# A change to a kernel

A Trainium2 kernel in raw Bass. Each change is traced through the code before it is run; then its result is given, and at the end why.

## The inputs

From the reference program:

~~~python
kernel_name = 'mk_seq_preln_d1_jaxref_r4_102af7'
~~~

The reference program's inputs, by name, type and shape:

~~~text
L0_attn_x: float32 [8, 512, 256]
L0_attn_qkv_w: float32 [768, 256]
L0_attn_out_w: float32 [256, 256]
L0_ffn_w1_w: float32 [1024, 256]
L0_ffn_w1_s: float32 [1024]
L0_ffn_w2_w: float32 [1024, 256]
L0_ffn_w2_s: float32 [1024]
L0_ffn_h1_w: float32 [1024, 1024]
L0_ffn_h1_s: float32 [1024]
L0_ffn_h2_w: float32 [1024, 1024]
L0_ffn_h2_s: float32 [1024]
L0_ffn_w3_w: float32 [256, 1024]
L0_ffn_w3_s: float32 [256]
~~~

## The kernel

This version passes the check below. Parts that the changes do not touch are left out, as marked.

~~~python
import concourse.bass as bass
from concourse import mybir
# ... lines 3 to 8 stand in the diff
ACT = mybir.ActivationFunctionType
AX = mybir.AxisListType
P = 128
NB, SEQ, EMB = 8, 512, 256
HEADS, HD = 16, 16
HID = 1024
NT = SEQ // P
NF = EMB // P
NH = HID // P
HPT = P // HD
NGLOB = 4
SCALE = HD ** -0.5
LN_EPS = 1e-5
FAR_OFF = 3.0e38
UH = 4
# ... lines 24 to 32 stand in the diff
PAIRS = HEADS // 2
SPLIT_SCALE = (-SCALE, 1.0)
SAVES = 2
T_LAG, PV_LAG = 2, 3
HALVES = 2 * UNITS
GATED = 2 * NH
DEEP = 2 * NH
HALF = SEQ // 2
STEPS = UNITS + NT
SLOTS, SLOT = NH, HID
# ... lines 43 to 49 left out
SHIFT, KNOWN = 3, UNITS
MASKED_RING = 4
DOWN_BANKS = (2, 3, 0, 1)
# ... lines 53 to 61 stand in the diff
    if value > 0:
        engine.wait_ge(semaphore, value)
def layer_kernel(nc, x, qkvT, outT, ffn_w, ffn_s, s3row, rope, mask, small, out):
# ... lines 65 to 71 left out
    W_DN = W_H2 + NH * HID
    def chunk_of_weights(n):
        if n < DN_AT:
            layer, m = divmod(n, NH)
            at = (W_H1, W_H2)[layer]
# ... lines 77 to 83 left out
    with ctx:
        def sem(name):
            return ctx.enter_context(nc.semaphore(name))
# ... lines 87 to 90 left out
        def sb(name, shape, dt=F32, at=None):
            size = 4
            for n in shape[1:]:
                size *= n
            if at is None:
                at = used[0]
                used[0] = (at + size + 31) // 32 * 32
                assert used[0] <= base + arena_bytes, (name, used[0] - base, arena_bytes)
            return nc.alloc_sbuf_tensor_at(name, shape, dt, offset=at)
# ... lines 100 to 121 left out
        Sm = sb("Sm", [P, SM_RING, UH, COLS])
        PT = sb("PT", [P, 2, 2, UH, P])
# ... lines 124 to 136 left out
        v_even = sb("v_even", [P, NT, EMB])
        v_odd = sb("v_odd", [P, NT, EMB])
        split = sb("split", [P, 4, SEQ], F32R)
        inv_sum = sb("inv_sum", [P, EMB])
        rinv_wide = sb("rinv_wide", [P, HEADS, HD])
        Vg = sb("Vg", [HEADS * NGLOB, EMB])
# ... lines 143 to 153 stand in the diff
        bn1 = sb("bn1", [P, NT, 6])
        mv1 = sb("mv1", [P, NT, 2])
# ... lines 156 to 158 left out
        mv2 = sb("mv2", [P, NT, 2])
# ... lines 160 to 169 left out
        msk = sb("msk", [P, 2, KEYS])
        consts = sb("consts", [P, small.shape[1]])
        vg_mask = sb("vg_mask", [HEADS * NGLOB, HEADS])
        at = 0
        ident = consts[:, at:at + P]
        at += P
        headmask = consts[:, at:at + HPT]
# ... lines 177 to 185 stand in the diff
            return MISC if b else bank[FIRST_QK_BANKS[n]]
        def q_of(b):
            return q if b else q_first
        def k_of(b):
            return k if b else k_first
# ... lines 191 to 197 left out
        msk_loaded = sem("msk_loaded")
# ... lines 199 to 227 left out
        xnT_done = sem("xnT_done")
        qk_done = sem("qk_done")
        cos_done = sem("cos_done")
        rot_done = sem("rot_done")
        sin_done = sem("sin_done")
        rope_done = sem("rope_done")
# ... lines 234 to 236 left out
        g_done = sem("g_done")
        gs_kept = sem("gs_kept")
        gmin_done = sem("gmin_done")
# ... lines 240 to 242 left out
        v_kept = sem("v_kept")
# ... lines 244 to 247 left out
        vg_kept = sem("vg_kept")
        gs_placed = sem("gs_placed")
        s_done = sem("s_done")
        s_free = sem("s_free")
        exp_done = sem("exp_done")
        rinv_done = sem("rinv_done")
# ... lines 254 to 261 stand in the diff
        glob_kept = sem("glob_kept")
        pv_done = sem("pv_done")
        pv_kept = sem("pv_kept")
        o_done = sem("o_done")
        x1_added = sem("x1_added")
# ... lines 267 to 296 left out
        def _(sp):
# ... lines 298 to 425 left out
            sp.wait_ge(y_stored, 16 * NT * NB)
        @block.tensor
        def _(pe):
            def misc_free(r, name):
# ... lines 430 to 439 left out
                if before is None:
                    return
# ... lines 442 to 449 stand in the diff
                b = r + 2
                misc_free(r, f"t{half}")
                for t in (2 * half, 2 * half + 1):
                    pe.wait_ge(xn1_done, NT * b + t + 1)
                    for f in range(NF):
                        mm = nc.tensor.transpose(MISC[:, f * 2 * P + t % 2 * P:f * 2 * P + (t % 2 + 1) * P],
                                                 x_in[:, t, f * P:(f + 1) * P], ident)
                mm.then_inc(ln1_turned, 1)
            def qk_projection(r, n):
# ... lines 459 to 461 left out
                if n == 0:
                    pe.wait_ge(xnT_done, NF * (b + 1))
                col = kind * EMB + f * P
                for kk in range(NF):
                    mm = nc.tensor.matmul(qk_bank(b, n)[:, :], qkv_w[:, kk, col:col + P], xnT[:, kk, :],
                                          start=(kk == 0), stop=(kk == NF - 1))
                mm.then_inc(qk_done, 1)
            def global_scores(r):
                b = r + 2
                misc_free(r, "gs")
# ... lines 472 to 482 stand in the diff
                for t in tiles:
                    if b == 1:
# ... lines 485 to 491 stand in the diff
                        mm = nc.tensor.matmul(v_bank(b, t), xnT[:, kk, t * P:(t + 1) * P],
                                              qkv_w[:, kk, 2 * EMB:3 * EMB], start=(kk == 0), stop=(kk == NF - 1))
                    mm.then_inc(v_done, 1)
            def values_of_first(r):
# ... lines 496 to 498 left out
                for kk in range(NF):
                    mm = nc.tensor.matmul(MISC[0:HEADS * NGLOB, 0:EMB],
                                          xnG[:, kk, :, :].rearrange("p h j -> p (h j)"),
                                          qkv_w[:, kk, 2 * EMB:3 * EMB], start=(kk == 0), stop=(kk == NF - 1))
                mm.then_inc(vg_done, 1)
            def scores(a, n):
# ... lines 505 to 511 left out
                if a == 0:
                    pe.wait_ge(q_masked, n + 1)
                    if g % 2 == 0 and i == 0:
                        pe.wait_ge(rope_done, g + 2)
                if n:
                    pe.wait_ge(s_free, HALVES * a + 2 * n)
                elif a:
                    pe.wait_ge(mul_done, GATED * a - 2)
                lo = 0 if i else P
                for half in range(2):
                    for c2 in range(2):
                        pair = g * UH // 2 + c2
                        keys = slice(i * P + lo - P, (i + 1) * P)
                        if a:
                            lhsT, rhs = Qs[:, pair, half, :], Ks[:, pair, keys]
                        else:
                            lhsT, rhs = q_masks[:, n % MASKED_RING, 2 * c2 + half, :], k_first[:, g // 2, keys]
# ... lines 529 to 554 stand in the diff
                i, g = n // GROUPS, n % GROUPS
                f = g * UH // HPT
                pe.wait_ge(cur_kept, UNITS * a + n + 1)
                if i:
                    pe.wait_ge(prev_kept, LATER * a + n - GROUPS + 1)
                if g == 0:
                    wait(pe, pv_kept, NT * a + i)
                if a == 0 and n == 0:
                    pe.wait_ge(rot_done, 2 * NF)
                out = bank[7][:, f * P:(f + 1) * P]
                v = (v_even, v_odd)[g % 2]
                for side in ((1, 0) if i else (1,)):
                    for c in range(UH):
# ... lines 568 to 579 stand in the diff
                    pe.wait_ge(rinv_spread, NT * a + i + 1)
                    for f in range(NF):
                        mm = nc.tensor.transpose(
                            bank[7][:, EMB + f * P:EMB + (f + 1) * P],
                            rinv_wide[:, f * HPT:(f + 1) * HPT, :].rearrange("p h d -> p (h d)"), ident)
                mm.then_inc(pv_done, 1)
            def out_projection(r, i):
# ... lines 587 to 591 left out
                for f in range(NF):
                    mm = nc.tensor.matmul(MISC[:, 0:EMB], featT[:, f, i * P:(i + 1) * P], out_w[:, f, :],
                                          start=(f == 0), stop=(f == NF - 1))
                mm.then_inc(o_done, 1)
# ... lines 596 to 662 left out
            def down_tile(r, t, general):
# ... lines 664 to 673 left out
                for kk in range(NH):
# ... lines 675 to 677 left out
                    for part, h in enumerate((a_hi, a_lo)):
# ... lines 679 to 681 left out
                        mm = nc.tensor.matmul(bank[DOWN_BANKS[t]][:, 0:EMB], lhsT,
                                              rhs.bitcast(F32) if general else rhs,
                                              start=(kk == 0 and part == 0), stop=(kk == NH - 1 and part == 1))
                mm.then_inc(down_done, 1)
            def step(r, n, general):
                nq = n if r >= 0 else n - SHIFT
                a, with_a, with_q, with_f = r + 1, has_a(r), has_q(r), r >= 0
                t = n - T_LAG
                if with_a and n < UNITS:
                    scores(a, n)
# ... lines 692 to 702 stand in the diff
                    for u in (n - PV_LAG - 1, n - PV_LAG):
                        if 0 <= u < UNITS:
                            weighted_values(a, u)
                if with_a and n == UNITS + 2:
# ... lines 707 to 710 left out
                    down_tile(r, n - DEEP, general)
# ... lines 712 to 718 stand in the diff
                    qk_projection(r, nq - QK_STEP)
                if with_q and nq == GS_STEP:
                    global_scores(r)
# ... lines 722 to 729 stand in the diff
                    if r == -1 and n >= UNITS:
# ... lines 731 to 767 left out
        def _(act):
            def keep_xnT(r, half):
                act.wait_ge(ln1_turned, NF * (r + 2) + half + 1)
                nc.scalar.copy(xnT[:, :, half * HALF:(half + 1) * HALF],
                               MISC[:, :].rearrange("p (f q) -> p f q", f=NF)).then_inc(xnT_done, 1)
            def split_hi(r, n):
                b, f, kind = r + 2, n // 2, n % 2
                act.wait_ge(rope_done, 2 * NF * b + n + 1)
                wait(act, split_saved[1 - f][kind], 16 * SAVES * (b - 1 + f))
                nc.scalar.activation(split[:, 2 * kind, :], (q, k)[kind][:, f, :], ACT.Copy,
                                     scale=SPLIT_SCALE[kind]).then_inc(qkhi_done, 1)
            def keep_v(r):
                b = r + 2
                if b:
                    act.wait_ge(pv_done, UNITS * b)
                else:
                    act.wait_ge(v_zeroed, 2)
                for t in range(NT):
                    act.wait_ge(v_done, NT * b + (t | 1 if b == 1 else t) + 1)
                    for unit, v in enumerate((v_even, v_odd)):
                        half = lambda tile: tile.rearrange("p (c u d) -> p c u d", u=2, d=HD)[:, :, unit, :]
# ... lines 789 to 814 stand in the diff
                sums, full, hi = ((b_sum, b_act, b_hi), (a_sum, a_act, a_hi))[layer]
                act.wait_ge(sum_kept, DEEP * r + NH * layer + m1)
                nc.scalar.activation(full[:, m0:m1, :], sums[:, m0:m1, :], ACT.Gelu)
                nc.scalar.activation(hi[:, m0:m1, :], sums[:, m0:m1, :], ACT.Gelu).then_inc(gelu_done, 1)
            def keep_x2hi(a, i):
                act.wait_ge(ln2_turned, NT * a + i + 1)
                nc.scalar.copy(x2_hi[:, :, i * P:(i + 1) * P],
                               MISC[:, 0:EMB].rearrange("p (f q) -> p f q", f=NF)).then_inc(x2hi_done, 1)
# ... lines 823 to 839 left out
            def gated(r):
                def up_hi(s):
# ... lines 842 to 844 left out
                    nc.scalar.copy(a_hi[:, m, cols], a_act[:, m, cols]).then_inc(uphi_done, 1)
                for s in range(GATED):
# ... lines 847 to 849 left out
                    nc.scalar.activation(silu[:, s % 4, :], bank[DOWN_BANKS[s % 4]][:, 0:HALF], ACT.Silu,
                                         scale=scales[:, 0, s % NH:s % NH + 1]).then_inc(silu_done, 1)
# ... lines 852 to 856 left out
            def beside_attention(r):
                a, with_a, with_q, with_f = r + 1, has_a(r), has_q(r), r >= 0
                for n in range(STEPS):
                    nq = n if r >= 0 else n - SHIFT
                    if with_q and nq - 1 in LN1_STEPS:
                        keep_xnT(r, nq - 1 - LN1_STEPS[0])
                    if with_q and 0 <= nq - QK_STEP - 2 < 2 * NF:
                        split_hi(r, nq - QK_STEP - 2)
# ... lines 865 to 872 stand in the diff
                            keep_prev(a, n - T_LAG)
# ... lines 874 to 880 stand in the diff
                        gelu(r, n // NH, 0)
# ... lines 882 to 912 left out
        def _(dve):
# ... lines 914 to 923 left out
            def rotary(b, n):
                dst = (q_of, k_of)[n % 2](b)[:, n // 2, :]
                dve.wait_ge(qk_done, 2 * NF * b + n + 1)
                if n >= 2:
                    dve.wait_ge(rope_done, 2 * NF * b + n - 1)
                nc.vector.tensor_tensor(dst, qk_bank(b, n)[:, :], cos_sin[:, 0, :], ALU.mult).then_inc(cos_done, 1)
                nc.vector.stream_shuffle(rot[:, n % 2, :], qk_bank(b, n)[:, :], [p ^ 1 for p in range(32)])\
                    .then_inc(rot_done, 1)
                if b == 0:
                    dve.wait_ge(rot_done, n + 1)
# ... lines 934 to 941 left out
            def global_keys(b):
                dve.wait_ge(rope_done, 2 * NF * (b + 1))
                nc.vector.tensor_tensor(
                    Kg[:, :, :, :], k_of(b)[:, :, 0:NGLOB].unsqueeze(2).broadcast_to([P, NF, HPT, NGLOB]),
                    headmask.unsqueeze(1).unsqueeze(3).broadcast_to([P, NF, HPT, NGLOB]), ALU.mult).then_inc(kg_done, 1)
# ... lines 947 to 958 stand in the diff
            def keep_vg(b):
# ... lines 960 to 962 left out
                nc.vector.tensor_tensor(
                    Vg[:, :].rearrange("p (h d) -> p h d", d=HD),
                    MISC[0:HEADS * NGLOB, 0:EMB].rearrange("p (h d) -> p h d", d=HD),
# ... lines 966 to 987 stand in the diff
                dve.wait_ge(exp_done, UNITS * a + GROUPS * (i + 1))
# ... lines 989 to 997 stand in the diff
                nc.vector.tensor_copy(inv_sum[:, :], bank[7][:, EMB:2 * EMB]).then_inc(inv_done, 1)
                dve.wait_ge(inv_done, NT * a + i + 1)
                nc.vector.tensor_tensor(featT[:, :, i * P:(i + 1) * P],
                                        bank[7][:, 0:EMB].rearrange("p (f q) -> p f q", f=NF),
                                        inv_sum[:, :].rearrange("p (f q) -> p f q", f=NF), ALU.mult)\
                    .then_inc(pv_kept, 1)
            def residual(a, i):
# ... lines 1005 to 1007 left out
                nc.vector.tensor_tensor(x1[:, i, :], x1[:, i, :], MISC[:, 0:EMB], ALU.add).then_inc(x1_added, 1)
                dve.wait_ge(x1_added, NT * a + i + 1)
                nc.vector.bn_stats(bn2[:, i, :], x1[:, i, :]).then_inc(bn2_done, 1)
                dve.wait_ge(bn2_done, NT * a + i + 1)
# ... lines 1012 to 1017 stand in the diff
                dve.wait_ge(x2hi_done, NT * a + i + 1)
                nc.vector.tensor_tensor(
                    x2_lo[:, :, i * P:(i + 1) * P], MISC[:, 0:EMB].rearrange("p (f q) -> p f q", f=NF),
                    x2_hi[:, :, i * P:(i + 1) * P].bitcast(F32), ALU.subtract).then_inc(x2lo_done, 1)
            def keep_sum(r, n):
                layer, m = n // NH, n % NH
                dve.wait_ge(deep_done, DEEP * r + n + 1)
                nc.vector.tensor_scalar((b_sum, a_sum)[layer][:, m, :], bank[n % 2][:, :],
                                        scales[:, 2 + layer, m:m + 1], None, ALU.mult).then_inc(sum_kept, 1)
            def finish_y(r, t):
                ps = bank[DOWN_BANKS[t]][:, 0:EMB]
                dve.wait_ge(down_done, NT * r + t + 1)
                nc.vector.tensor_tensor(ps, ps, s3[:, :], ALU.mult).then_inc(down_scaled, 1)
# ... lines 1031 to 1033 left out
                nc.vector.tensor_tensor(y_acc[:, t, :], y_acc[:, t, :], ps, ALU.add).then_inc(y_done, 1)
            def look_at_late(j):
                if j == 1:
                    dve.wait_ge(h2_staged[0], 16)
                else:
                    dve.wait_ge(late_seen, j - 1)
                    if j % 2 == 0:
# ... lines 1041 to 1046 stand in the diff
            def no_low_bits():
                dve.wait_ge(low_added, 1)
                nc.vector.tensor_scalar(exact_int[:, :], bank[0][0:1, 0:1], 0.0, None, ALU.is_ge).then_inc(low_ready, 1)
            def gated(r):
                for s in range(GATED):
                    half, m = s // NH, s % NH
# ... lines 1053 to 1055 left out
                    nc.vector.scalar_tensor_tensor(a_act[:, m, half * HALF:(half + 1) * HALF],
                                                   bank[DOWN_BANKS[s % 4]][:, HALF:SEQ], scales[:, 1, m:m + 1],
                                                   silu[:, s % 4, :], ALU.mult, ALU.mult).then_inc(mul_done, 1)
                    if s == 4:
                        keep_x2lo(r, NT - 1)
            def beside_attention(r):
                a, b, with_a, with_q, with_f = r + 1, r + 2, has_a(r), has_q(r), r >= 0
                for n in range(STEPS):
# ... lines 1064 to 1093 left out
                    if with_q:
# ... lines 1095 to 1100 left out
                        if 0 <= nq - QK_STEP - 2 < 2 * NF:
                            split_lo(b, nq - QK_STEP - 2)
                        if nq == KG_STEP:
# ... lines 1104 to 1109 stand in the diff
                        keep_global_scores(0)
                        take_global_min(0)
# ... lines 1112 to 1128 left out
            nc.vector.tensor_reduce(vg_mask[:, :], ident[0:HEADS * NGLOB, 0:HEADS * NGLOB]
                                    .rearrange("p (h j) -> p h j", j=NGLOB), AX.X, ALU.add).then_inc(mask_made, 1)
# ... lines 1131 to 1140 left out
        def _(pool):
# ... lines 1142 to 1149 left out
            def spread_first(b):
                pool.wait_ge(xnT_done, NF * b + 1)
                wait(pool, vg_done, b)
                nc.gpsimd.tensor_copy(xnG[:, :, :, :], xnT[:, :, 0:NGLOB].unsqueeze(2).broadcast_to([P, NF, HEADS, NGLOB]))\
                    .then_inc(xg_done, 1)
            def rotary(b, n):
                dst = (q_of, k_of)[n % 2](b)[:, n // 2, :]
                if b:
                    pool.wait_ge(rot_done, 2 * NF * b + n + 1)
# ... lines 1159 to 1162 left out
                nc.gpsimd.tensor_tensor(dst, dst, rot[:, n % 2, :], ALU.add).then_inc(rope_done, 1)
            def mask_queries(n):
                i, g = n // GROUPS, n % GROUPS
                pool.wait_ge(rope_done, 2 * (g // 2) + 1)
                if n >= MASKED_RING:
                    pool.wait_ge(s_done, 2 * (n - MASKED_RING) + 2)
                nc.gpsimd.tensor_tensor(
                    q_masks[:, n % MASKED_RING, :, :], q_first[:, g // 2, i * P:(i + 1) * P].unsqueeze(1).broadcast_to([P, UH, P]),
# ... lines 1171 to 1178 stand in the diff
                pool.wait_ge(rinv_done, NT * a + i + 1)
                wait(pool, pv_done, UNITS * a + GROUPS * i)
                nc.gpsimd.tensor_copy(rinv_wide[:, :, :], rinv[:, :].unsqueeze(2).broadcast_to([P, HEADS, HD]))\
# ... lines 1182 to 1202 stand in the diff
                pool.wait_ge(rstd2_done, NT * a + i + 1)
# ... lines 1204 to 1209 stand in the diff
                if slot in UP_SLOTS:
                    pool.wait_ge(up_staged, 16)
# ... lines 1212 to 1218 left out
            def deep_lo(r, layer, part):
                hi, lo, full = ((b_hi, b_lo, b_act), (a_hi, a_lo, a_act))[layer]
# ... lines 1221 to 1232 left out
            def beside_attention(r):
                a, b, with_a, with_q, with_f = r + 1, r + 2, has_a(r), has_q(r), r >= 0
                for n in range(STEPS):
                    nq = n if r >= 0 else n - SHIFT
# ... lines 1237 to 1244 left out
                    if r == -1 and n in (2, 4, 6, 8):
                        place_weights(UP_SLOTS[n // 2 - 1])
# ... lines 1247 to 1255 stand in the diff
                            ln2(a, i)
                            if r >= 0 and i < 2:
# ... lines 1258 to 1264 left out
                    if with_q and 0 <= nq - QK_STEP - 1 < 2 * NF:
                        rotary(b, nq - QK_STEP - 1)
                    if with_f and n % NH == 5 and n < 2 * NH:
# ... lines 1268 to 1281 stand in the diff
                nc.gpsimd.memset(Qs[rows, :, half, :].bitcast(F32), 0.0).then_inc(q_zeroed, 1)
            pool.wait_ge(q_zeroed, 2)
            pool.wait_ge(consts_loaded, 16)
            ln1(0)
# ... lines 1286 to 1296 stand in the diff
                beside_attention(r)
def rope_tables(np):
    inv_freq = (np.float32(1.0) / np.float32(10000.0)
                ** (np.arange(0, HD, 2, dtype=np.float32) / np.float32(HD))).astype(np.float32)
# ... lines 1301 to 1308 left out
    before, own = np.where(kj >= qi, 0.0, FAR_OFF), np.where(kj <= qi, 0.0, FAR_OFF)
# ... lines 1310 to 1312 left out
    headmask = np.where(rows[:, None] // HD == np.arange(HPT)[None, :], -SCALE, 0.0).astype(np.float32)
    minus_half = np.full((P, 1), -0.5, np.float32)
    pick = np.zeros((P, UH * NGLOB), np.float32)
# ... lines 1316 to 1350 left out
~~~

## The check

Each version is built for the chip and then run in the instruction-level simulator with its race detector on. The run must end, and the outputs must be finite and agree with the reference within bounds. A version can fail by a data race, a semaphore race, a deadlock, NaN or inf, wrong values, a read of memory that it has not written, or a refusal by the build. The simulator fills memory that was never written with NaN and refuses most reads of bytes that still belong to an earlier tile.

## Change 1, to the kernel above

~~~diff
--- before.py
+++ after.py
@@ -3,6 +3,7 @@
 from contextlib import ExitStack
 F32 = mybir.dt.float32
 F32R = mybir.dt.float32r
+U32 = mybir.dt.uint32
 U16 = mybir.dt.uint16
 I32 = mybir.dt.int32
 ALU = mybir.AluOpType
@@ -24,9 +25,9 @@
 UNITS = NT * HEADS // UH
 GROUPS = HEADS // UH
 LATER = UNITS - GROUPS
-FAR = UNITS - 2 * GROUPS
 KEYS = 2 * P
-COLS = KEYS + NGLOB
+MORE = NGLOB + 1
+COLS = P + MORE
 SM_RING = 3
 STAT_RING = 4
 PARTS = 4
@@ -53,9 +54,9 @@
 FIRST_QK_BANKS = (0, 1, 7, 6)
 GELU_TILES = ((0, 4), (4, 6), (6, 7), (7, 8))
 BEFORE = ("t0", "t1", "gs", "vg")
-ROUND = ("t0", "t1", "qk0", "qk1", "qk2", "qk3", "o0", "gs", "o1", "pg0", "o2", "n0", "pg1", "n1", "n2", "o3",
+ROUND = ("t0", "t1", "qk0", "qk1", "qk2", "qk3", "o0", "pg0", "gs", "o1", "pg1", "o2", "n0", "pg2", "n1", "n2", "o3",
          "vg", "n3")
-OPENING = ("t0", "t1", "qk0", "qk1", "o0", "qk2", "qk3", "o1", "gs", "pg0", "o2", "n0", "pg1", "n1", "n2", "o3",
+OPENING = ("t0", "t1", "qk0", "qk1", "o0", "qk2", "qk3", "pg0", "o1", "gs", "pg1", "o2", "n0", "pg2", "n1", "n2", "o3",
            "vg", "n3")
 LN1_STEPS, QK_STEP, KG_STEP, GS_STEP = (1, 2), 3, 8, 10
 def wait(engine, semaphore, value):
@@ -143,11 +144,15 @@
         xnG = sb("xnG", [P, NF, HEADS, NGLOB])
         PgT = sb("PgT", [HEADS * NGLOB, P])
         Kg = sb("Kg", [P, NF, HPT, NGLOB])
-        Pg = sb("Pg", [P, 2, NF, UH, 2, NGLOB])
-        Gs = sb("Gs", [P, 2, HEADS, NGLOB])
-        Gs_next = sb("Gs_next", [P, 2, HEADS, NGLOB])
-        gmin = sb("gmin", [P, 2, HEADS])
-        gmin_next = sb("gmin_next", [P, 2, HEADS])
+        Pg = sb("Pg", [P, NT - 1, NF, UH, 2, NGLOB])
+        Gs = sb("Gs", [P, NT - 1, HEADS, MORE])
+        Gs_next = sb("Gs_next", [P, NT - 1, HEADS, MORE])
+        gmin = sb("gmin", [P, NT - 1, HEADS])
+        gmin_next = sb("gmin_next", [P, NT - 1, HEADS])
+        back_qk = sb("back_qk", [P, NF, SEQ - P])
+        back_pv = sb("back_pv", [P, 2, NF, UH, 2, HD])
+        back_mask = sb("back_mask", [P, NT - 1, HEADS])
+        turned_prev = sb("turned_prev", [P, P])
         smin = sb("smin", [P, STAT_RING, UH])
         rowsum = sb("rowsum", [P, 2, HEADS])
         rinv = sb("rinv", [P, HEADS])
@@ -177,9 +182,13 @@
         at += HPT
         minus_half = consts[:, at:at + 1]
         at += 1
+        pick = consts[:, at:at + UH * NGLOB]
         assert at + UH * NGLOB + 4 * UH == small.shape[1]
-        def unit_scores(n, lo=0, hi=KEYS):
+        def unit_scores(n, lo=0, hi=P):
             return Sm[:, n % SM_RING, :, lo:hi]
+        own_mask = msk[:, 0, P:KEYS]
+        merged_mask = (msk[:, 0, 0:P], msk[:, 1, 0:P])
+        turned_cur = msk[:, 1, P:KEYS]
         bank = [ctx.enter_context(nc.psum_tensor(f"bank{i}", [P, 512], F32)) for i in range(8)]
         MISC = bank[6]
         def qk_bank(b, n):
@@ -254,8 +263,14 @@
         rinv_spread = sem("rinv_spread")
         inv_done = sem("inv_done")
         pg_done = sem("pg_done")
-        cur_turned = sem("cur_turned")
-        prev_turned = sem("prev_turned")
+        turned = sem("turned")
+        masks_cleared = sem("masks_cleared")
+        masks_begun = sem("masks_begun")
+        masks_made = sem("masks_made")
+        back_done = sem("back_done")
+        back_weighed = sem("back_weighed")
+        merged = sem("merged")
+        prev_copied = sem("prev_copied")
         glob_turned = sem("glob_turned")
         cur_kept = sem("cur_kept")
         prev_kept = sem("prev_kept")
@@ -442,8 +457,8 @@
                 r, name = before
                 a, b, i = r + 1, r + 2, int(name[-1]) if name[-1].isdigit() else 0
                 done, count = {
-                    "t": (xnT_done, NF * b + i + 1), "q": (rot_done, 2 * NF * b + i + 1), "g": (gs_kept, b + 1),
-                    "v": (vg_kept, b + 1), "o": (x1_added, NT * a + i + 1), "p": (glob_kept, 2 * a + i + 1),
+                    "t": (xnT_done, NF * b + i + 1), "q": (rot_done, 2 * NF * b + i + 1), "g": (gs_kept, 2 * (b + 1)),
+                    "v": (vg_kept, b + 1), "o": (x1_added, NT * a + i + 1), "p": (glob_kept, (NT - 1) * a + i + 1),
                     "n": (x2lo_done, NT * a + i + 1)}[name[0]]
                 wait(pe, done, count)
             def ln1_transposes(r, half):
@@ -472,11 +487,17 @@
                 if b == 0:
                     pe.wait_ge(rot_done, 2 * NF)
                 pe.wait_ge(kg_done, b + 1)
-                for i in range(2):
+                for i in range(NT - 1):
                     for f in range(NF):
                         col = (i * NF + f) * HPT * NGLOB
-                        mm = nc.tensor.matmul(MISC[:, col:col + HPT * NGLOB], q_of(b)[:, f, (i + 2) * P:(i + 3) * P],
-                                              Kg[:, f, :, :].rearrange("p h j -> p (h j)"), start=True, stop=True)
+                        nc.tensor.matmul(MISC[:, col:col + HPT * NGLOB], q_of(b)[:, f, (i + 1) * P:(i + 2) * P],
+                                         Kg[:, f, :, :].rearrange("p h j -> p (h j)"), start=True, stop=True)
+                pe.wait_ge(back_done, b + 1)
+                for i in range(NT - 1):
+                    for f in range(NF):
+                        col = (NT - 1) * HEADS * NGLOB + (i * NF + f) * HPT
+                        mm = nc.tensor.matmul(MISC[:, col:col + HPT], back_qk[:, f, i * P:(i + 1) * P], headmask,
+                                              start=True, stop=True)
                 mm.then_inc(g_done, 1)
             def v_projection(r, tiles=range(NT)):
                 b = r + 2
@@ -485,7 +506,8 @@
                         if t == 0:
                             pe.wait_ge(low_ready, 1)
                     elif t < 2:
-                        wait(pe, (prev_kept, cur_kept)[t], (LATER, UNITS)[t] * (b - 1))
+                        wait(pe, cur_kept, UNITS * b)
+                        wait(pe, prev_kept, LATER * b)
                     else:
                         pe.wait_ge(v_kept, 2 * NT * b + 2 * (t - 1))
                     for kk in range(NF):
@@ -529,26 +551,21 @@
                         mm = nc.tensor.matmul(bank[2 + half][:, c2 * KEYS + lo:(c2 + 1) * KEYS], lhsT, rhs,
                                               start=True, stop=True)
                     mm.then_inc(s_done, 1)
-            def turn_cur(a, n):
+            def turn(a, n):
                 pe.wait_ge(exp_done, UNITS * a + n + 1)
-                if n:
-                    pe.wait_ge(cur_kept, UNITS * a + n)
+                if n < 2:
+                    pe.wait_ge(v_kept, 2 * NT * (a + 1))
                 else:
-                    pe.wait_ge(v_kept, 2 * NT * (a + 1))
+                    pe.wait_ge(cur_kept, UNITS * a + n - 1)
+                    if n - 2 >= GROUPS:
+                        pe.wait_ge(prev_copied, LATER * a + n - 2 - GROUPS + 1)
                 for c in range(UH):
-                    mm = nc.tensor.transpose(bank[5][:, c * P:(c + 1) * P], unit_scores(n, P)[:, c, :], ident)
-                mm.then_inc(cur_turned, 1)
-            def turn_prev(a, n):
-                if n < GROUPS:
-                    return
-                wait(pe, prev_kept, LATER * a + n - GROUPS)
-                for c in range(UH):
-                    mm = nc.tensor.transpose(bank[4][:, c * P:(c + 1) * P], Sm[:, n % SM_RING, c, 0:P], ident)
-                mm.then_inc(prev_turned, 1)
+                    mm = nc.tensor.transpose(bank[4 + n % 2][:, c * P:(c + 1) * P], unit_scores(n)[:, c, :], ident)
+                mm.then_inc(turned, 1)
             def turn_globals(r, i):
                 a = r + 1
                 misc_free(r, f"pg{i}")
-                pe.wait_ge(pg_done, FAR * a + GROUPS * (i + 1))
+                pe.wait_ge(pg_done, LATER * a + GROUPS * (i + 1))
                 nc.tensor.transpose(MISC[0:HEADS * NGLOB, 0:P], Pg[:, i, :, :, :, :].rearrange("p f c u j -> p (f c u j)"),
                                     ident).then_inc(glob_turned, 1)
             def weighted_values(a, n):
@@ -568,12 +585,17 @@
                         col = f * P + 32 * c
                         mm = nc.tensor.matmul(out[32 * c:32 * c + 32, :], v[:, i - 1 + side, col:col + 32],
                                               PT[:, n % 2, side, c, :], start=(g == 0 and side == 1),
-                                              stop=(g == GROUPS - 1 and side == (0 if i else 1) and i < 2),
+                                              stop=(g == GROUPS - 1 and not i),
                                               skip_group_check=True)
                 if g == GROUPS - 1:
-                    if i > 1:
+                    if i:
+                        pe.wait_ge(back_weighed, LATER * a + GROUPS * i)
+                        for f in range(NF):
+                            nc.tensor.matmul(bank[7][:, f * P:(f + 1) * P],
+                                             back_pv[:, i % 2, f, :, :, :].rearrange("p c u d -> p (c u d)"), ident,
+                                             start=False, stop=False, skip_group_check=True)
                         pe.wait_ge(vg_kept, a + 1)
-                        pe.wait_ge(glob_kept, 2 * a + i - 1)
+                        pe.wait_ge(glob_kept, (NT - 1) * a + i)
                         for f in range(NF):
                             mm = nc.tensor.matmul(bank[7][:, f * P:(f + 1) * P], Vg[:, f * P:(f + 1) * P], PgT[:, :],
                                                   start=False, stop=(f == NF - 1), skip_group_check=True)
@@ -692,11 +714,9 @@
                 if with_f and n < DEEP:
                     deep_quarter(r, n, 0, general)
                 if with_a and 0 <= t < UNITS:
-                    turn_cur(a, t)
+                    turn(a, t)
                 if with_f and n < DEEP:
                     deep_quarter(r, n, 1, general)
-                if with_a and 0 <= t < UNITS:
-                    turn_prev(a, t)
                 if with_f and n < DEEP:
                     deep_quarter(r, n, 2, general)
                 if with_a and n % 2 == 0:
@@ -712,7 +732,7 @@
                 if with_a and n in (UNITS, UNITS + 2):
                     ln2_transposes(r, n - UNITS)
                 if with_a and n == UNITS + 1:
-                    turn_globals(r, 1)
+                    turn_globals(r, 2)
                 if with_q and nq in LN1_STEPS:
                     ln1_transposes(r, nq - LN1_STEPS[0])
                 if with_q and 0 <= nq - QK_STEP < 2 * NF:
@@ -722,8 +742,8 @@
                 if with_a:
                     if (i := tile_at(n, 7)) is not None:
                         out_projection(r, i)
-                    if n == 13:
-                        turn_globals(r, 0)
+                    if n in (9, 13):
+                        turn_globals(r, n // 13)
             def beside_attention(r, general, first=0):
                 for n in range(first, STEPS):
                     step(r, n, general)
@@ -789,26 +809,26 @@
                         nc.scalar.copy(half(v[:, t, :]), half(v_bank(b, t))).then_inc(v_kept, 1)
             def exponentials(a, n):
                 i, g, r = n // GROUPS, n % GROUPS, n % STAT_RING
-                c0, c1 = (0 if i else P), (COLS if i > 1 else KEYS)
+                cols = COLS if i else P
                 act.wait_ge(s_free, HALVES * a + 2 * n + 2)
-                if i > 1:
-                    act.wait_ge(gs_placed, FAR * a + n - 2 * GROUPS + 1)
+                if i:
+                    act.wait_ge(gs_placed, LATER * a + n - GROUPS + 1)
                 if i > 1 and g == 0:
                     act.wait_ge(rinv_done, NT * a + i - 1)
                 for c in range(UH):
-                    row = unit_scores(n, c0, c1)[:, c, :]
+                    row = unit_scores(n, 0, cols)[:, c, :]
                     col = g // 2 * HPT + 2 * c + g % 2
                     ex = nc.scalar.activation(row, row, ACT.Exp, bias=smin[:, r, c:c + 1], scale=-1.0,
                                               accum_out=rowsum[:, i % 2, col:col + 1])
                 ex.then_inc(exp_done, 1)
             def keep_prev(a, n):
-                act.wait_ge(prev_turned, LATER * a + n - GROUPS + 1)
+                act.wait_ge(cur_kept, UNITS * a + n + 1)
                 wait(act, pv_done, UNITS * a + n - 1)
-                nc.scalar.copy(PT[:, n % 2, 0, :, :].rearrange("p c q -> p (c q)"), bank[4][:, :])\
-                    .then_inc(prev_kept, 1)
+                nc.scalar.copy(PT[:, n % 2, 0, :, :].rearrange("p c q -> p (c q)"), bank[4 + n % 2][:, :])\
+                    .then_inc(prev_copied, 1)
             def keep_globals(a, i):
-                act.wait_ge(glob_turned, 2 * a + i + 1)
-                wait(act, pv_done, UNITS * a + (3 * GROUPS if i else 0))
+                act.wait_ge(glob_turned, (NT - 1) * a + i + 1)
+                wait(act, pv_done, UNITS * a + (GROUPS * (i + 1) if i else 0))
                 nc.scalar.copy(PgT[:, :], MISC[0:HEADS * NGLOB, 0:P]).then_inc(glob_kept, 1)
             def gelu(r, layer, part):
                 m0, m1 = GELU_TILES[part]
@@ -865,8 +885,8 @@
                     if with_f and n in (NH, 2 * NH):
                         gelu(r, n // NH - 1, 3)
                     if with_a:
-                        if n == 14:
-                            keep_globals(a, 0)
+                        if n in (10, 14):
+                            keep_globals(a, n // 14)
                         if n < UNITS:
                             exponentials(a, n)
                         if GROUPS <= n - T_LAG < UNITS:
@@ -874,7 +894,7 @@
                         if n == UNITS:
                             keep_x2hi(a, 0)
                         if n == UNITS + 1:
-                            keep_globals(a, 1)
+                            keep_globals(a, 2)
                         if n in (UNITS + 2, UNITS + 3):
                             keep_x2hi(a, n - UNITS - 1)
                     if with_f and n % NH == 4 and n < 2 * NH:
@@ -947,12 +967,15 @@
             def keep_global_scores(b):
                 dve.wait_ge(g_done, b + 1)
                 wait(dve, gs_current, b)
-                nc.vector.tensor_copy(Gs_next[:, :, :, :].rearrange("p i h j -> p (i h j)"),
-                                      MISC[:, 0:2 * HEADS * NGLOB]).then_inc(gs_kept, 1)
-                dve.wait_ge(gs_kept, b + 1)
-                nc.vector.tensor_reduce(gmin_next[:, :, :].rearrange("p i h -> p (i h)"),
-                                        Gs_next[:, :, :, :].rearrange("p i h j -> p (i h) j"),
-                                        AX.X, ALU.min).then_inc(gmin_done, 1)
+                split = (NT - 1) * HEADS * NGLOB
+                next_gs = Gs_next[:, :, :, :].rearrange("p i h j -> p (i h) j")
+                nc.vector.tensor_copy(next_gs[:, :, 0:NGLOB], MISC[:, 0:split].rearrange("p (m j) -> p m j", j=NGLOB))\
+                    .then_inc(gs_kept, 1)
+                nc.vector.tensor_tensor(next_gs[:, :, NGLOB], MISC[:, split:split + (NT - 1) * HEADS],
+                                        back_mask[:, :, :].rearrange("p i h -> p (i h)"), ALU.add).then_inc(gs_kept, 1)
+                dve.wait_ge(gs_kept, 2 * (b + 1))
+                nc.vector.tensor_reduce(gmin_next[:, :, :].rearrange("p i h -> p (i h)"), next_gs, AX.X, ALU.min)\
+                    .then_inc(gmin_done, 1)
             def take_global_min(b):
                 dve.wait_ge(gmin_done, b + 1)
                 nc.vector.tensor_copy(gmin[:, :, :], gmin_next[:, :, :]).then_inc(gmin_current, 1)
@@ -966,22 +989,29 @@
                     vg_mask[:, :].unsqueeze(2).broadcast_to([HEADS * NGLOB, HEADS, HD]), ALU.mult).then_inc(vg_kept, 1)
             def masked_min(a, n):
                 i, g, r = n // GROUPS, n % GROUPS, n % STAT_RING
-                lo = 0 if i else P
-                if n >= GROUPS + SM_RING:
-                    dve.wait_ge(prev_turned, LATER * a + n - SM_RING - GROUPS + 1)
-                elif n >= SM_RING:
-                    dve.wait_ge(cur_turned, UNITS * a + n - SM_RING + 1)
-                if n == 2 * GROUPS:
+                if n >= SM_RING:
+                    dve.wait_ge(turned, UNITS * a + n - SM_RING + 1)
+                if n == GROUPS:
                     dve.wait_ge(gmin_current, a + 1)
+                if i:
+                    for half in range(2):
+                        dve.wait_ge(s_done, HALVES * a + 2 * n + half + 1)
+                        sides = bank[2 + half][:, :].rearrange("p (c s k) -> p c s k", c=2, s=2)
+                        nc.vector.copy_predicated(sides[:, :, 1, :],
+                                                  own_mask.bitcast(U32).unsqueeze(1).broadcast_to([P, 2, P]),
+                                                  sides[:, :, 0, :]).then_inc(merged, 1)
                 for half in range(2):
-                    dve.wait_ge(s_done, HALVES * a + 2 * n + half + 1)
+                    if i:
+                        dve.wait_ge(merged, 2 * (LATER * a + n - GROUPS) + half + 1)
+                    else:
+                        dve.wait_ge(s_done, HALVES * a + 2 * n + half + 1)
                     for c2 in range(2):
                         c = 2 * c2 + half
                         h = g * UH + c
                         tt = nc.vector.tensor_tensor_reduce(
-                            out=unit_scores(n, lo)[:, c, :], in0=bank[2 + half][:, c2 * KEYS + lo:(c2 + 1) * KEYS],
-                            in1=msk[:, int(i == 1), lo:KEYS], scale=1.0,
-                            scalar=gmin[:, i - 2, h:h + 1] if i > 1 else FAR_OFF,
+                            out=unit_scores(n)[:, c, :], in0=bank[2 + half][:, c2 * KEYS + P:(c2 + 1) * KEYS],
+                            in1=merged_mask[i == 1] if i else own_mask, scale=1.0,
+                            scalar=gmin[:, i - 1, h:h + 1] if i else FAR_OFF,
                             op0=ALU.add, op1=ALU.min, accum_out=smin[:, r, c:c + 1])
                     tt.then_inc(s_free, 1)
             def inverse_sums(a, i):
@@ -989,9 +1019,10 @@
                 wait(dve, rinv_spread, NT * a + i)
                 nc.vector.reciprocal(rinv[:, :], rowsum[:, i % 2, :]).then_inc(rinv_done, 1)
             def keep_cur(a, n):
-                dve.wait_ge(cur_turned, UNITS * a + n + 1)
+                dve.wait_ge(turned, UNITS * a + n + 1)
                 wait(dve, pv_done, UNITS * a + n - 1)
-                nc.vector.tensor_copy(PT[:, n % 2, 1, :, :].rearrange("p c q -> p (c q)"), bank[5][:, :])\
+                nc.vector.tensor_tensor(PT[:, n % 2, 1, :, :], bank[4 + n % 2][:, :].rearrange("p (c q) -> p c q", q=P),
+                                        turned_cur.unsqueeze(1).broadcast_to([P, UH, P]), ALU.mult)\
                     .then_inc(cur_kept, 1)
             def keep_heads(a, i):
                 dve.wait_ge(pv_done, UNITS * a + GROUPS * (i + 1))
@@ -1012,6 +1043,8 @@
                 nc.vector.bn_aggr(mv2[:, i, :], bn2[:, i, :]).then_inc(mv2_done, 1)
             def ln2_apply(a, i):
                 dve.wait_ge(rstd2_done, NT * a + i + 1)
+                if a + 1 < NB:
+                    dve.wait_ge(back_done, a + 2)
                 nc.vector.tensor_scalar(xn2[:, i, :], x1[:, i, :], mv2[:, i, 0:1], rstd2[:, i:i + 1],
                                         ALU.subtract, ALU.mult).then_inc(xn2_done, 1)
             def keep_x2lo(a, i):
@@ -1041,6 +1074,18 @@
                         dve.wait_ge(h2_staged[j // 2], 16)
                 first = stage_a[:, 0, :].bitcast(I32)
                 nc.vector.tensor_tensor(first, first, stage_a[:, j, :].bitcast(I32), ALU.bitwise_or).then_inc(late_seen, 1)
+            def make_masks():
+                dve.wait_ge(masks_cleared, 3)
+                nc.vector.tensor_copy(msk[:, 1, 0:NGLOB], own_mask[:, 0:NGLOB]).then_inc(masks_made, 1)
+                nc.vector.scalar_tensor_tensor(turned_cur, own_mask, 1.0, ident, ALU.is_ge, ALU.add)\
+                    .then_inc(masks_begun, 1)
+                nc.vector.tensor_reduce(mv2[:, 0, 0:1], pick, AX.X, ALU.add).then_inc(masks_begun, 1)
+                dve.wait_ge(masks_begun, 2)
+                nc.vector.tensor_scalar(turned_prev[:, :], turned_cur, -1.0, 1.0, ALU.mult, ALU.add)\
+                    .then_inc(masks_made, 1)
+                nc.vector.tensor_scalar(back_mask[:, 0, :], back_mask[:, 0, :], mv2[:, 0, 0:1], FAR_OFF / UH,
+                                        ALU.add, ALU.mult).then_inc(masks_made, 1)
+                dve.wait_ge(masks_made, 3)
             def low_bits():
                 dve.wait_ge(low_summed, CHECKS + 1)
                 nc.vector.tensor_reduce(low_all[:, :], low_sum[:, :], AX.X, ALU.max).then_inc(low_found, 1)
@@ -1104,6 +1149,8 @@
                             global_keys(b)
                         if n == UNITS:
                             take_global_min(b)
+                    if r == -1 and n == 0:
+                        make_masks()
                     if r == -1 and n == 1:
                         global_keys(0)
                     if r == -1 and n == 2:
@@ -1171,8 +1218,8 @@
                     headmask[:, g % 2 * UH:(g % 2 + 1) * UH].unsqueeze(2).broadcast_to([P, UH, P]), ALU.mult)\
                     .then_inc(q_masked, 1)
             def take_global_scores(b):
-                pool.wait_ge(gs_kept, b + 1)
-                wait(pool, gs_placed, FAR * b)
+                pool.wait_ge(gs_kept, 2 * (b + 1))
+                wait(pool, gs_placed, LATER * b)
                 nc.gpsimd.tensor_copy(Gs[:, :, :, :].rearrange("p i h j -> p (i h j)"),
                                       Gs_next[:, :, :, :].rearrange("p i h j -> p (i h j)")).then_inc(gs_current, 1)
             def spread_rinv(a, i):
@@ -1182,21 +1229,41 @@
                     .then_inc(rinv_spread, 1)
             def place_global(a, n):
                 i, g, m = n // GROUPS, n % GROUPS, n - SM_RING
-                if n == 2 * GROUPS:
+                if n == GROUPS:
                     pool.wait_ge(gs_current, a + 1)
-                if m >= 2 * GROUPS:
-                    pool.wait_ge(pg_done, FAR * a + m - 2 * GROUPS + 1)
-                elif a:
-                    pool.wait_ge(pg_done, FAR * a)
-                nc.gpsimd.tensor_copy(unit_scores(n, KEYS, COLS), Gs[:, i - 2, g * UH:(g + 1) * UH, :])\
+                taken = LATER * a + max(m - GROUPS + 1, 0)
+                wait(pool, pg_done, taken)
+                wait(pool, back_weighed, taken)
+                nc.gpsimd.tensor_copy(unit_scores(n, P, COLS), Gs[:, i - 1, g * UH:(g + 1) * UH, :])\
                     .then_inc(gs_placed, 1)
             def pack_global(a, n):
                 i, g = n // GROUPS, n % GROUPS
                 pool.wait_ge(exp_done, UNITS * a + n + 1)
                 if g == 0:
-                    wait(pool, glob_turned, 2 * (a - 1) + i - 1)
-                nc.gpsimd.tensor_copy(Pg[:, i - 2, g // 2, :, g % 2, :], Sm[:, n % SM_RING, :, KEYS:COLS])\
-                    .then_inc(pg_done, 1)
+                    wait(pool, glob_turned, (NT - 1) * (a - 1) + i)
+                nc.gpsimd.tensor_copy(Pg[:, i - 1, g // 2, :, g % 2, :], unit_scores(n, P, P + NGLOB)).then_inc(pg_done, 1)
+            def weigh_back(a, n):
+                i, g = n // GROUPS, n % GROUPS
+                if n == GROUPS:
+                    pool.wait_ge(v_kept, 2 * NT * (a + 1))
+                if g == 0:
+                    wait(pool, pv_done, UNITS * a + (2 * GROUPS if i == 3 else 0))
+                values = (v_even, v_odd)[g % 2][:, i - 1, :].rearrange("p (f c u d) -> p f c u d", f=NF, u=2, d=HD)
+                nc.gpsimd.tensor_tensor(back_pv[:, i % 2, g // 2, :, g % 2, :], values[:, g // 2, :, g % 2, :],
+                                        unit_scores(n, P + NGLOB, COLS).broadcast_to([P, UH, HD]), ALU.mult)\
+                    .then_inc(back_weighed, 1)
+            def mask_prev(a, n):
+                pool.wait_ge(prev_copied, LATER * a + n - GROUPS + 1)
+                if a == 0 and n == GROUPS:
+                    pool.wait_ge(masks_made, 3)
+                side = PT[:, n % 2, 0, :, :]
+                nc.gpsimd.tensor_tensor(side, side, turned_prev[:, :].unsqueeze(1).broadcast_to([P, UH, P]), ALU.mult)\
+                    .then_inc(prev_kept, 1)
+            def products_back(b):
+                pool.wait_ge(rope_done, 2 * NF * (b + 1))
+                wait(pool, g_done, b)
+                nc.gpsimd.tensor_tensor(back_qk[:, :, :], q_of(b)[:, :, P:SEQ], k_of(b)[:, :, 0:SEQ - P], ALU.mult)\
+                    .then_inc(back_done, 1)
             def ln2(a, i):
                 rsqrt(a, i, mv2, ve2, rstd2, mv2_done, ve2_done, rstd2_done)
             def ln2_apply(a, i):
@@ -1204,6 +1271,7 @@
                 if i == 0 and a + 1 < NB:
                     pool.wait_ge(split_done, 2 * NF * (a + 1))
                     pool.wait_ge(kg_done, a + 2)
+                    pool.wait_ge(back_done, a + 2)
                 nc.gpsimd.tensor_scalar(xn2[:, i, :], x1[:, i, :], mv2[:, i, 0:1], rstd2[:, i:i + 1],
                                         ALU.subtract, ALU.mult).then_inc(xn2_done, 1)
             def place_weights(slot):
@@ -1247,9 +1315,13 @@
                     if with_f and n in (NH, 2 * NH):
                         deep_lo(r, n // NH - 1, 2)
                         deep_lo(r, n // NH - 1, 3)
+                    if with_q and nq == KG_STEP:
+                        products_back(b)
                     if with_a:
-                        if 2 * GROUPS <= n + 1 < UNITS:
+                        if GROUPS <= n + 1 < UNITS:
                             place_global(a, n + 1)
+                        if GROUPS <= n - T_LAG < UNITS:
+                            mask_prev(a, n - T_LAG)
                         if (i := tile_at(n, 5)) is not None:
                             spread_rinv(a, i)
                         if n < UNITS + 1 and (i := tile_at(n, 8)) is not None:
@@ -1268,14 +1340,17 @@
                         deep_lo(r, n // NH, 0)
                     if with_f and n % NH == 6 and n < 2 * NH:
                         deep_lo(r, n // NH, 1)
-                    if with_a and 2 * GROUPS <= n - 1 < UNITS:
+                    if with_a and GROUPS <= n - 1 < UNITS:
                         pack_global(a, n - 1)
+                        weigh_back(a, n - 1)
                     if with_q and n == UNITS:
                         take_global_scores(b)
             for unit, v in enumerate((v_odd, v_even)):
                 nc.gpsimd.memset(v[:, :, :].rearrange("p t (c u d) -> p (t c) u d", u=2, d=HD)[:, :, unit, :], 0.0)\
                     .then_inc(v_zeroed, 1)
             pool.wait_ge(v_zeroed, 2)
+            nc.gpsimd.memset(back_mask[:, :, :], 0.0).then_inc(masks_cleared, 1)
+            pool.wait_ge(masks_cleared, 1)
             for half in range(2):
                 rows = slice((1 - half) * PARTS * HD, (2 - half) * PARTS * HD)
                 wait(pool, q_zeroed, half)
@@ -1286,11 +1361,15 @@
             spread_first(0)
             pool.wait_ge(rope_loaded, 16)
             rotary(0, 0)
+            pool.wait_ge(msk_loaded, 16)
+            for m in merged_mask:
+                nc.gpsimd.memset(m, 0.0).then_inc(masks_cleared, 1)
             rotary(0, 1)
             mask_queries(0)
             rotary(0, 2)
             mask_queries(1)
             rotary(0, 3)
+            products_back(0)
             beside_attention(-1)
             for r in range(NB):
                 gated(r)
~~~

### Trace

**1. Hunks in order.**
- U32 is added. FAR is dropped. MORE=5 and COLS=133. ROUND and OPENING gain pg2 and reorder the MISC users.
- Pg, Gs, gmin grow to three tiles. back_qk, back_pv, back_mask and turned_prev are new.
- Views of msk: own_mask, merged_mask, turned_cur. Semaphores: `turned`, masks_*, back_*, merged, prev_copied.
- PE: misc counts, global_scores with 48 further columns, v_projection waits, one `turn` into bank 4+n%2, turn_globals for i=0..2 at n=9, 13, 17, and a back matmul into bank 7.
- ACT: exponentials width, keep_prev, keep_globals.
- DVE: keep_global_scores, masked_min with copy_predicated, keep_cur with a multiply, ln2_apply, make_masks.
- Pool: place_global, pack_global, weigh_back, mask_prev, products_back, memsets.

**2. Is the merged window the same set of keys?** Own mask: 0 where kj<=qi; before mask: 0 where kj>=qi. The merge keeps the current key where kj<=qi and takes the previous one where kj>qi (FAR_OFF as U32 is nonzero). The previous key kj==qi, at distance 128, is left over. `back_qk = q[P:SEQ] * k[0:SEQ-P]` against headmask (-SCALE) gives precisely that score, with the negative sign the min and `scale=-1.0` expect. The key set is complete.

**3. Double counting of globals in tile 1?** Its previous keys 0..3 are globals. `msk[:, 1, 0:NGLOB]` receives own_mask, so they get FAR only when kj>qi. The distance-128 key of rows 0..3 is also global; back_mask[:,0] = (0+sum(pick))*FAR_OFF/4. The fill of pick is left out; a row sum of 4 on rows 0..3 gives 3.0e38, finite. Its shape UH*NGLOB and the divisor fit that. For i=2,3 merged_mask[0] is zero and back_mask is zero.

**4. Transposed masks.** turned_cur = (own_mask>=1)+ident is 1 for free>=partition, thus key<=query. turned_prev = 1-that, key>query. keep_cur and mask_prev split one transposed block accordingly. For i=0 only side 1 is used.

**5. make_masks ordering.** Pool: back_mask memset gives masks_cleared 1, then the two msk memsets after `msk_loaded` give 3. DVE waits 3. The pick sum and turned_cur give masks_begun 2 before their readers; masks_made reaches 3, which DVE and Pool wait for. mv2[:,0,0:1] is reused later only after the DVE wait on 3. Pool reaches the memsets after rotary(0,0), before its attention loop, so DVE step 0 is not stuck on a later Pool step.

**6. Are copy_predicated operands legal?** Output and data are in bank 2+half, the mask is in SBUF: one tensor input from PSUM, which meets the Trainium skill's PSUM page limit. The element is 4 bytes wide. All start at partition 0. Whether the builder counts the predicated output as an input, the Trainium skill does not say. Shapes [P,2,128] match. For i>=1 `lo=0`, so side 0 is written. Counts: n=4, a=0: merged waits 1, 2; n=15: 23, 24; a=1, n=4: 25, 26. PE rewrites the bank only after s_free 2n. The min reads after merged. Closed.

**7. Banks 4 and 5.** turn(n) waits cur_kept 16a+n-1 (unit n-2) and prev_copied for n-2>=4: n=6 waits 1, n=15 waits 12a+10, unit 13. Could ACT and DVE collide on the bank? keep_prev begins with `act.wait_ge(cur_kept, UNITS * a + n + 1)`, so no. For n<2, v_kept covers v_bank; v_projection now waits cur_kept 16b and prev_kept 12b. Would that hang? keep_v waits pv_done 16b before freeing those banks, so the projection belongs after attention b-1, where PE has met both counts in weighted_values. Its call site is left out.

**8. Sm columns.** place_global(n) for m=n-3 waits both pg_done and back_weighed at 12a+max(m-3,0): n=4 gives 12a, n=7 gives 12a+1 (unit 4), n=15 gives 12a+9 (unit 12). pack and weigh for unit n-3 run at Pool step n-2, the placement at n-1. masked_min waits `turned` of n-3. No overlap.

**9. back_pv.** Slot i%2; i=3 waits pv_done 16a+8, i=1 and 2 wait 16a. PE waits back_weighed 12a+4i before the matmul, with pv_done incremented later, so reading v also finishes before keep_v. The product back_pv.T @ ident lands on partitions (c u d), matching `out[32*c:...]`. `start=False` adds onto bits set by the unit matmuls for both f: the g==0 start per quadrant clears, g=0 writes f=0, g=2 writes f=1.

**10. MISC chain.** r>=0: qk3 at 6, o0 7, pg0 9, gs 10, o1 11, pg1 13, o2 15, n0 16, pg2 17, n1 18: ROUND agrees. r=-1: qk3 and pg0 at 9, o1 11, gs and pg1 at 13: OPENING agrees. Does pg0 at step 9 hang on rot_done of qk3? DVE must do that rotary without scores(10). Its call site is left out, but the opening already has qk1 and o0 in one PE step 7 with the same kind of wait, in a version that ends; the same DVE lag serves both. Columns: 192+48=240, within one bank.

**11. Globals counts.** keep_globals waits glob_turned 3a+i+1 and pv_done 16a, +8, +12. weighted_values tile i waits glob_kept 3a+i. Tile 1: pack(7) at Pool 8, transpose at PE 9, copy at the start of ACT 10, use at PE 10. No cycle. Pg reuse waits 3(a-1)+i. gs_kept doubled is matched in misc_free, DVE and Pool.

**12. Pool's new waits.** mask_prev(n-2) at step n needs ACT and DVE step n, which need mask_queries and place_global of earlier Pool steps or earlier in this one. PT slots: keep_prev waits pv_done of n-2. products_back stands before Pool's ln2_apply in step 8, so back_done a+2 is met in order; at r=-1 it falls at step 11, before gs at 13. The DVE ln2_apply call site is left out; it shares bytes with k, so it already has to follow the split work.

**13. First globals.** place_global(4) runs at Pool step 3 and waits gs_current 1, formerly step 7. DVE keeps the scores at step 2. The call take_global_scores(0) is left out; a place after step 3's placement would hang Pool on itself. The printed lines show no such place.

**14. Space.** Sm shrinks by 3\*4\*127\*4=6096 bytes. Additions: Pg 256, Gs pair 896, gmin pair 128, back_qk 3072, back_pv 2048, back_mask 192, turned_prev 512, together 7104. Net +1008 bytes; the arena total cannot be formed.

**15. Weighing.** No printed line fails. The riskiest new access is the two-engine read of bank 4+n%2, closed by keep_prev's cur_kept wait and turn's prev_copied wait. The remaining risk is a hang at Pool step 3 if the first Gs copy comes late, then a build refusal over space or copy_predicated. The forecast is a pass.

Verdict before the run: it passes the check (chance of passing: 77 in 100).

### Result

The version passed the check. It also gave the right result on a Trainium2 chip.

## Why change 1 passed

A near version failed with a data race:

~~~text
PsumBankConflict: PSUM bank conflict (core 0): Activation READ(bank4) and the earlier DVE READ(bank4) both use PSUM bank 4, partitions 0-31, and nothing orders them: the earlier instruction is DVE instruction #117 and engine Activation is only synchronized with DVE instructions through #116.
Prior Instruction I-19137 : DVE TensorTensor wait:S[pv_done]>=3 out=[dt.float32@PT_69_set+512:[[2048, 128], [1, 512]]] in=[dt.float32@bank4_set:[[512, 128], [1, 512]], dt.float32@msk_117_set+384:[[512, 128], [0, 4], [1, 128]]] op=AluOpType.mult  update:S[cur_kept]++1
[cut]
~~~

From that version to this one:

~~~diff
--- before.py
+++ after.py
@@ -734,6 +734,4 @@
                 if with_a and n == UNITS + 1:
                     turn_globals(r, 2)
-                if with_a and n == 9:
-                    turn_globals(r, 0)
                 if with_q and nq in LN1_STEPS:
                     ln1_transposes(r, nq - LN1_STEPS[0])
@@ -745,6 +743,6 @@
                     if (i := tile_at(n, 7)) is not None:
                         out_projection(r, i)
-                    if n == 13:
-                        turn_globals(r, 1)
+                    if n in (9, 13):
+                        turn_globals(r, n // 13)
             def beside_attention(r, general, first=0):
                 for n in range(first, STEPS):
@@ -825,5 +823,5 @@
                 ex.then_inc(exp_done, 1)
             def keep_prev(a, n):
-                act.wait_ge(turned, UNITS * a + n + 1)
+                act.wait_ge(cur_kept, UNITS * a + n + 1)
                 wait(act, pv_done, UNITS * a + n - 1)
                 nc.scalar.copy(PT[:, n % 2, 0, :, :].rearrange("p c q -> p (c q)"), bank[4 + n % 2][:, :])\
@@ -1318,4 +1316,6 @@
                         deep_lo(r, n // NH - 1, 2)
                         deep_lo(r, n // NH - 1, 3)
+                    if with_q and nq == KG_STEP:
+                        products_back(b)
                     if with_a:
                         if GROUPS <= n + 1 < UNITS:
@@ -1341,6 +1341,4 @@
                     if with_f and n % NH == 6 and n < 2 * NH:
                         deep_lo(r, n // NH, 1)
-                    if with_q and nq == KG_STEP:
-                        products_back(b)
                     if with_a and GROUPS <= n - 1 < UNITS:
                         pack_global(a, n - 1)
~~~

The easiest place to break was the sharing of banks 4 and 5. Previously keep_cur read `bank[5]` and keep_prev read `bank[4]`. Now one `turn` fills `bank[4 + n % 2]`, and DVE's keep_cur and ACT's keep_prev both read it for every unit from 4 on. The skill's PSUM page decides the case: two engines on one bank and quadrant at once collide, reads against reads included. `act.wait_ge(cur_kept, UNITS * a + n + 1)` makes ACT start only after DVE's read of that unit has completed.

The near version had `act.wait_ge(turned, UNITS * a + n + 1)`, which orders ACT behind PE only. Its message prints the DVE read: bank4, `wait:S[pv_done]>=3`, `update:S[cur_kept]++1`. Since `UNITS * a + n - 1` is 3, this is unit 4 of a=0, the first that keep_prev also reads. ACT was ordered with DVE through #116, not #117.

The bank's next writer is held by `turn`: it waits for cur_kept of unit n-2 and, from n=6, for prev_copied 12a+n-5, which is unit n-2 again. The other differing hunks move calls and do not order these two reads.

The trace in hindsight. Step 7 decided it: it asked whether ACT and DVE could collide on the bank and closed that with the line the near version lacks. Recounted: 7104 - 6096 = 1008 bytes, merged 23 and 24 at n=15, prev_copied 12a+10 at n=15, 192+48 columns.

Steps 7, 10, 12 and 13 rest partly on left-out call sites (v_projection, the DVE rotary, DVE ln2_apply, take_global_scores(0)); step 3 takes the fill of pick as likely, and step 10 argues from the DVE lag. The result settles that space suffices, copy_predicated builds, and no hang occurs at Pool step 3 or PE step 9. The chip run gave the right result too.

To carry over. When a change makes two engines read a PSUM bank that each formerly had to itself, check that one waits for the other's completion, since a wait on the bank's writer alone leaves the two reads free to collide.
